# A change to a kernel

A Trainium2 kernel in raw Bass. Each change is traced through the code before it is run; then its result is given, and at the end why.

## The inputs

From the reference program:

~~~python
kernel_name = 'mk_adaln_d1_jaxref_r4_26d60f'
~~~

The reference program's inputs, by name, type and shape:

~~~text
L0_attn_X: float32 [2, 1024, 512]
L0_attn_W_in: float32 [512, 1536]
L0_attn_b_in: float32 [1536]
L0_attn_W_out: float32 [512, 512]
L0_attn_b_out: float32 [512]
L0_attn_gamma: float32 [512]
L0_attn_beta: float32 [512]
L0_ffn_gate_w: float32 [512, 8]
L0_ffn_w_gate: float32 [8, 512, 352]
L0_ffn_w_up: float32 [8, 512, 352]
L0_ffn_w_down: float32 [8, 352, 512]
L0_ffn_sw_gate: float32 [512, 704]
L0_ffn_sw_up: float32 [512, 704]
L0_ffn_sw_down: float32 [704, 512]
L0_c: float32 [2, 512]
L0_wmod: float32 [512, 3072]
~~~

## The kernel

This version passes the check below. Parts that the changes do not touch are left out, as marked.

~~~python
import numpy as np
import concourse.bass as bass
from concourse import mybir
from contextlib import ExitStack
F32, F32R, I32 = mybir.dt.float32, mybir.dt.float32r, mybir.dt.int32
ALU, ACT, AX = mybir.AluOpType, mybir.ActivationFunctionType, mybir.AxisListType
P = 128
B, S, D = 2, 1024, 512
T = B * S
NT = T // P
NB = NT // B
GT = 4
GN = GT * P
NG = T // GN
DC = D // P
Q4 = P // 4
ROT = D // 2
EPS = 1e-5
E, H, HS = 8, 352, 704
SM = [min(P, HS - P * m) for m in range(-(-HS // P))]
RM = [min(P, H - P * m) for m in range(-(-H // P))]
NS, NR = len(SM), len(RM)
CT = 5
CAP = (CT - 1) * P + P // 2
CR = [min(P, CAP - P * j) for j in range(CT)]
ROUNDS = -(-T // CAP)
MORE = 2 * T // (CAP + 1)
ENTRIES = E + MORE + (E + MORE) % 2
COLS = ENTRIES * CT
# ... lines 30 to 35 stand in the diff
BY_VECTOR = ("c1", "mod", "qbias", "a0", "a1")
SLOT_A = {1: ["s1"], 2: ["sin_b"], 3: ["q0"], 4: ["q2"]}
SLOT_B = {0: ["sin_a", "cos_a"], 1: ["c1"], 2: ["cos_b"], 3: ["q1"], 4: ["q3"], 5: ["mod"], 6: ["qbias"], 9: ["a0"]}
def build(nc, X, W_in, b_in, W_out, b_out, gamma, beta, gate_w, w_gate, w_up, w_down,
          sw_gate, sw_up, sw_down, c, wmod, cos_t, sin_t, out):
# ... lines 41 to 46 left out
    with ctx:
        ctx.enter_context(nc.allow_non_contiguous_dma(reason="vectors of a few hundred values"))
        def sem(name):
            return ctx.enter_context(nc.semaphore(name))
        def region(stack):
            return lambda name, shape, dt=F32: stack.enter_context(nc.sbuf_tensor(name, shape, dt))
        sb = region(ctx)
# ... lines 54 to 60 stand in the diff
            al("xt_head", [P, NG // 2, 2 * DC * GN])
            slots = al("slots", [P, 4, 4 * D])
# ... lines 63 to 69 stand in the diff
            ksb = al("ksb", [P, 2, D])
            tq = al("tq", [P, 2, D])
# ... lines 72 to 90 left out
        bc_s = sb("bc_s", [P, B, D])
        bc_c = sb("bc_c", [P, B, D])
# ... lines 93 to 96 left out
        bc_sb, bc_cb, bc_g = bc_s, bc_gb, bc_c
# ... lines 98 to 171 left out
        with ExitStack() as routing:
# ... lines 173 to 178 left out
            both = al("both", [P, NT, E])
# ... lines 180 to 188 left out
        ewst = sb("ewst", [P, 2, NR * D])
# ... lines 190 to 193 left out
        with ExitStack() as one_hot_phase:
            al = region(one_hot_phase)
            hot_row = al("hot_row", [P, HOTS, P], F32R)
            hot_col = al("hot_col", [P, HOTS, 3, COLS], F32R)
            iota_c = al("iota_c", [P, max(P, COLS)])
# ... lines 199 to 204 stand in the diff
        early = slots[:, 0:2, :].rearrange("p s (h n) -> p (s h) n", h=2)
        rawkv = [slots[:, 2 + i, :].rearrange("p (k n) -> p k n", k=DC) for i in range(2)]
        cos, sin = slots[:, 0, 0:S], slots[:, 0, S:2 * S]
        MOD_SLOT = (2, 3, 1, 0)
        bank = [ctx.enter_context(nc.psum_tensor(f"bank{i}", [P, GN], F32)) for i in range(8)]
        T_BANKS, K_BANKS, V_BANKS, W_BANK, MISC_BANK = (0, 1), (2, 4), (3, 5), 6, 7
# ... lines 211 to 216 stand in the diff
            return bank[(6, 7, 0)[t % 3] if t < NT - GT else (6, 7)[t % 2]]
        consts, marks = sem("consts"), sem("marks")
        c_in, small_in, brow_in = sem("c_in"), sem("small_in"), sem("brow_in")
        early_in = [sem(f"early_in{k}") for k in range(DC)]
# ... lines 221 to 227 stand in the diff
        mod_rows, mod_out = sem("mod_rows"), sem("mod_out")
        ga_in, sb_in, cb_in, gb_in = sem("ga_in"), sem("sb_in"), sem("cb_in"), sem("gb_in")
# ... lines 230 to 258 left out
        s_down_mm, s_row = sem("s_down_mm"), sem("s_row")
# ... lines 260 to 262 left out
        ew_hi, ew_lo = sem("ew_hi"), sem("ew_lo")
        gi_ready, si_ready, picked_in = sem("gi_ready"), sem("si_ready"), [sem(f"picked_in{i}") for i in range(2)]
# ... lines 265 to 277 stand in the diff
            j = t % GT
            return xt[:, t // GT, part, :, j * P:(j + 1) * P]
# ... lines 280 to 283 left out
        def _(sp):
            def load_shared_in(k):
                at, full = slice(k * P, (k + 1) * P), HS - SM[-1]
                sp.dma_start(sgraw[:, k, 0:HS], sw_gate[at, :]).then_inc(sg_in[k], 16)
                sp.dma_start(sgraw[:, k, UP_LAST:UP_COL], sw_up[at, full:HS]).then_inc(sg_in[k], 16)
                sp.dma_start(sgraw[:, k, UP_COL:], sw_up[at, 0:full]).then_inc(sg_in[k], 16)
            def load_shared_down():
                full = (NS - 1) * P
                sp.dma_start(sdraw[:, 0:NS - 1, :], sw_down[0:full, :].rearrange("(k p) n -> p k n", p=P))\
                    .then_inc(sd_in, 16)
                for at in (0, SM[-1]):
                    sp.dma_start(sdraw[at:at + SM[-1], NS - 1, :], sw_down[full:HS, :]).then_inc(sd_in, 16)
            def load_x(n):
                if n >= GT:
                    sp.wait_ge(x_read, n - GT + 1)
# ... lines 299 to 305 stand in the diff
                                 src[2 * h * P:2 * (h + 1) * P, :].rearrange("(k p) n -> p k n", k=2)).then_inc(arrives, 16)
            def spread_mod(v, dst, arrives):
                sp.dma_start(dst[:, :, :], mod_d[:, v * D:(v + 1) * D].partition_broadcast(P)).then_inc(arrives, 16)
            for k in range(DC):
                sp.dma_start(early[:, k, :], wmod[k * P:(k + 1) * P, 0:2 * D]).then_inc(early_in[k], 16)
# ... lines 311 to 348 left out
            for v, part in enumerate((1, 0, 0, 1)):
                sp.dma_start(mod_d[:, v * D:(v + 1) * D], mrow[Q4 * v:Q4 * v + B, part, :]).then_inc(mod_out, 16)
# ... lines 351 to 383 left out
            def store_s(t):
                sp.wait_ge(s_row, t + 1)
# ... lines 386 to 388 left out
            def load_expert(w, par, pieces=range(3)):
                e = w if isinstance(w, int) else nc.sync.value_load(ent[0:1, bass.ds(w, 1)], min_val=0, max_val=E - 1)
                before = None if isinstance(w, int) else [sp.snap(3 * w + q - 1) for q in range(3)]
                for q in pieces:
                    slot = (par + q) % 2
# ... lines 394 to 397 left out
                    if q < 2:
                        src = (w_gate, w_up)[q][bass.ds(e, 1), :, :].rearrange("e (k p) n -> p (e k) n", p=P)
                        dst = ewst[:, slot, 0:DC * H].rearrange("p (k n) -> p k n", k=DC)
                        sp.dma_start(dst, src).then_inc(ew_in[q], 16)
                    else:
                        full = H // P
                        dst = ewst[:, slot, 0:full * D].rearrange("p (k n) -> p k n", k=full)
                        src = w_down[bass.ds(e, 1), 0:full * P, :].rearrange("e (k p) n -> p (e k) n", p=P)
                        sp.dma_start(dst, src).then_inc(ew_in[q], 16)
# ... lines 407 to 428 left out
        def _(pool):
# ... lines 430 to 498 left out
            def gather(w, par):
                pool.tensor_copy(gi[:, par, :], gidx[:, bass.ds(w * CT, CT)]).then_inc(gi_ready, 1)
                pool.wait_ge(gi_ready, w + 1)
                if not isinstance(w, int):
                    pool.wait_ge(rt_mm, CT * (w - 1))
# ... lines 504 to 510 left out
            def scatter(u, par):
                pool.tensor_copy(si[:, par, :], tab[:, bass.ds(u * CT, CT)]).then_inc(si_ready, 1)
                pool.wait_ge(si_ready, u + 1)
                for j in range(CT):
                    pool.wait_ge(y_ready, CT * u + j + 1 + 1)
                    pool.nop(nofuse=True)
                    pool.indirect_dma_start(out=out, out_offset=bass.IndirectOffsetOnAxis(ap=si[0:CR[j], par, j:j + 1], axis=0),
                                            in_=y[0:CR[j], j, :], in_offset=None, compute_op=ALU.add).then_inc(y_out, 16)
                pool.wait_ge(y_out, 16 * CT * (u + 1))
# ... lines 520 to 539 left out
        def _(act):
            def shared_in_hi(k):
                act.wait_ge(sg_in[k], 48)
                nc.scalar.activation(sgu[:, 0, k, :], sgraw[:, k, :], ACT.Copy).then_inc(sg_hi, 1)
            def shared_down_hi(half):
                act.wait_ge(sd_in, 48)
                at = slice(half * NS // 2, (half + 1) * NS // 2)
                nc.scalar.activation(sd[:, 0, at, :], sdraw[:, at, :], ACT.Copy).then_inc(sd_hi, 1)
# ... lines 548 to 552 left out
            def bias_row_hi(i):
                act.wait_ge(bias_mm, i + 1)
                nc.scalar.activation((bk, bv)[i][:, :], bank[(W_BANK, MISC_BANK)[i]][:, :], ACT.Copy).then_inc(bias_hi, 1)
# ... lines 556 to 561 left out
            def tokens_hi(t):
# ... lines 563 to 565 left out
                nc.scalar.activation(tokens(t, 0), chunked(bank[T_BANKS[t % 2]][:, :]), ACT.Copy).then_inc(t_hi, 1)
            def k_row(t):
# ... lines 568 to 570 left out
                nc.scalar.activation(ksb[:, t % 2, :], bank[K_BANKS[t % 2]][:, :], ACT.Copy).then_inc(k_copied, 1)
# ... lines 572 to 582 left out
            def read_misc(name):
# ... lines 584 to 590 left out
                else:
                    half = slice(0, GT) if name[-1] == "a" else slice(GT, NB)
# ... lines 593 to 598 left out
            def a_rows(b):
                act.wait_ge(w_mm, NB * (b + 1))
                nc.scalar.activation(arow[:, b, :], bank[W_BANK][:, b * ROT:(b + 1) * ROT], ACT.Copy).then_inc(arow_ready, 1)
            def scaled_q(b, k):
# ... lines 603 to 608 left out
                nc.scalar.activation(swq[:, 0, k, :], wqT[:, k, :], ACT.Copy, scale=a_col[:, b, k:k + 1]).then_inc(swq_hi, 1)
            act.wait_ge(c_in, 16 * B)
            nc.scalar.activation(scT[:, :, :], cT[:, :, :], ACT.Silu)
            nc.scalar.activation(scw[:, :, :, :], cT[:, :, :].unsqueeze(3).to_broadcast([P, DC, B, Q4 // B]),
                                 ACT.Silu).then_inc(sc_ready, 1)
            act.wait_ge(first_mm, 1)
            nc.scalar.activation(mrow[:, 0, :], bank[MISC_BANK][:, :], ACT.Copy).then_inc(first_row, 1)
            act.wait_ge(spread_mm, 1)
            nc.scalar.activation(bc_s[:, 0, :], bank[K_BANKS[0]][:, :], ACT.Copy).then_inc(s0_ready, 1)
# ... lines 618 to 627 left out
            for t in range(NT):
# ... lines 629 to 643 left out
                if t in (7, 8):
                    act.wait_ge(wo_in, 32)
                    for k in (2 * (t - 7), 2 * (t - 7) + 1):
                        nc.scalar.activation(wo[:, 0, k, :], rawo[:, k, :], ACT.Copy).then_inc(wo_hi, 1)
# ... lines 648 to 656 left out
            def m_block_hi(b, i):
                act.wait_ge(m32_ready, DC * b + i + 1)
                nc.scalar.activation(mw[:, b, 0, i, :], m32[:, i, :], ACT.Copy).then_inc(m_hi, 1)
# ... lines 660 to 664 left out
            def tokens2_hi(t):
# ... lines 666 to 673 left out
                nc.scalar.activation(tokens(t, 0), src, ACT.Copy).then_inc(t2_hi, 1)
            def read_parts(g):
# ... lines 676 to 678 left out
                nc.scalar.activation(turned, bank[PART_BANK][:, 0:P], ACT.Copy).then_inc(parts_read, 1)
            def s_silu_of(g, m):
# ... lines 681 to 687 left out
                nc.scalar.activation(gbuf[n % 3][0:r, :], bank[gate_banks(g, m)[0]][0:r, :], ACT.Silu).then_inc(s_silu, 1)
            def s_hi_of(g, m):
# ... lines 690 to 694 left out
                nc.scalar.activation(gtS[0:r, m, 0, :], gbuf[n % 3][0:r, :], ACT.Copy).then_inc(s_hi, 1)
# ... lines 696 to 700 left out
            nc.scalar.activation(bh[:, :], junk[:, :], ACT.Copy).then_inc(bh_hi, 1)
# ... lines 702 to 720 left out
            def shared(g):
# ... lines 722 to 729 left out
                s_hi_of(g, NS - 1)
                if not g:
# ... lines 732 to 748 stand in the diff
                    act.wait_ge(rt_mm, CT * w + s + 1)
                    src = bank[RT_BANKS[(par + s) % 2]]
                    if s < DC:
                        nc.scalar.activation(ht[par][:, 0, s, 0:GN], src[:, :], ACT.Copy).then_inc(rt_hi, 1)
                    else:
                        nc.scalar.activation(ht[par][:, 0, :, GN:CAP], chunked(src[:, :])[:, :, 0:CR[-1]],
                                             ACT.Copy).then_inc(rt_hi, 1)
            def select_gb(u, par, j):
                if j == 0:
                    act.wait_ge(wc_ready, u + 1)
# ... lines 759 to 773 stand in the diff
                    act.wait_ge(down_mm, CT * u + 1)
                nc.scalar.activation(gtR[0:r, 0, m, half * HALF:(half + 1) * HALF], gbuf[c % 3][0:r, 0:HALF],
                                     ACT.Copy)\
                    .then_inc(r_hi, 1)
# ... lines 778 to 789 left out
            picked_hi(0, 0, range(CT))
# ... lines 791 to 795 left out
            nc.scalar.preload_act_table(ACT.Silu)
            def pair(first, last):
                for par in range(2):
# ... lines 799 to 806 stand in the diff
                        for j in GB_AT[c]:
# ... lines 808 to 810 left out
                    r_hi_of(u, par, 2 * NR - 1)
                    if ahead:
                        picked_hi(u + 1, 1 - par, ROWS_AT[2 * NR - 1])
# ... lines 814 to 819 left out
        def _(dve):
# ... lines 821 to 825 left out
            def shared_in_lo(k):
                dve.wait_ge(sg_hi, k + 1)
                dve.tensor_tensor(sgu[:, 1, k, :], sgraw[:, k, :], sgu[:, 0, k, :].bitcast(F32), ALU.subtract)\
                    .then_inc(sg_lo, 1)
            def shared_down_lo(half):
                dve.wait_ge(sd_hi, half + 1)
                at = slice(half * NS // 2, (half + 1) * NS // 2)
                dve.tensor_tensor(sd[:, 1, at, :], sdraw[:, at, :], sd[:, 0, at, :].bitcast(F32), ALU.subtract)\
# ... lines 834 to 861 left out
            def tokens_lo(t):
                dve.wait_ge(t_hi, t + 1)
                dve.tensor_tensor(tokens(t, 1), chunked(bank[T_BANKS[t % 2]][:, :]), tokens(t, 0).bitcast(F32),
                                  ALU.subtract).then_inc(t_lo, 1)
            def weights_lo(i, chunks=range(DC)):
                for k in chunks:
                    dve.wait_ge(w_hi, DC * i + k + 1)
                    dve.scalar_tensor_tensor(wkv[:, 1, i, k, :], rawkv[i][:, k, :], gb_col[:, 0, k:k + 1],
                                             wkv[:, 0, i, k, :].bitcast(F32), ALU.mult, ALU.subtract).then_inc(w_lo, 1)
            def bias_rows(i):
                dve.wait_ge(bias_hi, i + 1)
                dve.scalar_tensor_tensor((bk, bv)[i][:, :], (bk, bv)[i][:, :].bitcast(F32), nodd[:, :],
                                         bank[(W_BANK, MISC_BANK)[i]][:, :], ALU.mult, ALU.add).then_inc(bias_ready, 1)
# ... lines 875 to 895 left out
            def read_misc(name):
                src = bank[MISC_BANK]
                dve.wait_ge(misc_mm, MISC.index(name) + 1)
                if name == "c1":
                    dve.tensor_scalar_add(bc_c[:, 1, :], src[:, :], 1.0).then_inc(misc_read, 1)
                elif name == "qbias":
                    dve.wait_ge(bias_in, 32)
                    dve.tensor_tensor(q_col[:, 0, :], src[:, 0:DC], b_col[:, :], ALU.add).then_inc(misc_read, 1)
# ... lines 904 to 911 left out
                else:
                    value, gate = mrow[:, 0, :], mrow[:, 1, :]
# ... lines 914 to 924 left out
            def scaled_q_lo(b, k):
                dve.wait_ge(swq_hi, DC * b + k + 1)
                dve.scalar_tensor_tensor(swq[:, 1, k, :], wqT[:, k, :], a_col[:, b, k:k + 1],
                                         swq[:, 0, k, :].bitcast(F32), ALU.mult, ALU.subtract).then_inc(swq_lo, 1)
# ... lines 929 to 984 left out
            def y_bias(b):
                at = slice(0, P) if b == 0 else slice(Q4, 2 * Q4)
# ... lines 987 to 991 left out
            def y_bias_rows():
                dve.wait_ge(bh_hi, 1)
                dve.scalar_tensor_tensor(bh[:, :], bh[:, :].bitcast(F32), nodd[:, :], junk[:, :],
                                         ALU.mult, ALU.add).then_inc(bh_ready, 1)
            def residual_part(t):
                n, b = NT + t, t // NB
                dve.wait_ge(xh_ready, t + 1)
                dve.scalar_tensor_tensor(u[:, t % 2, :], bc_g[:, b, :], std1[:, t:t + 1], xring[:, n % GT, :],
                                         ALU.add, ALU.mult).then_inc(x_read, 1)
            def second_rows(t):
# ... lines 1002 to 1006 left out
                dve.scalar_tensor_tensor(rows[:, j, :], u[:, t % 2, :], mv1[:, t, 0:1], bank[Y_BANKS[t % 2]][:, :],
                                         ALU.add, ALU.add).then_inc(x2_ready, 1)
                dve.wait_ge(x2_ready, t + 1)
                statistics(rows[:, j, :], mv2[:, t, :], ve[:, 2, t:t + 1], ve3_ready)
            def ffn_rows(t):
# ... lines 1012 to 1018 left out
                dve.scalar_tensor_tensor(hx[:, j, :], hx[:, j, :], rs[:, 2, t:t + 1], bc_sb[:, b, :],
                                         ALU.mult, ALU.add).then_inc(h2_ready, 1)
            def tokens2_lo(t):
                dve.wait_ge(t2_hi, t + 1)
                dve.tensor_tensor(tokens(t, 1), chunked(bank[T2_BANKS[t % 2]][:, :]), tokens(t, 0).bitcast(F32),
                                  ALU.subtract).then_inc(t2_lo, 1)
            def s_mul_of(g, m):
# ... lines 1026 to 1028 left out
                up = bank[gate_banks(g, m)[0]][r:P, :] if r == P // 2 else bank[gate_banks(g, m)[1]][0:r, :]
                dve.tensor_tensor(gbuf[n % 3][0:r, :], gbuf[n % 3][0:r, :], up, ALU.mult)\
                    .then_inc(s_mul, 1)
            def s_lo_of(g, m):
# ... lines 1033 to 1035 left out
                to = gtS[:, m, 1, :] if r == P else gtS[r:P, m, 0, :]
# ... lines 1037 to 1048 left out
            for b in range(B):
                last = dve.tensor_tensor(bc_g[:, b, :], bc_c[:, b, :], bc_ga[:, b, :], ALU.mult)
# ... lines 1051 to 1078 left out
            def one_hots(first, n):
                for i in range(first, min(first + n, PAIRS)):
                    k, t, at = i // NT, i % NT, i % HOTS
                    if i >= HOTS:
                        dve.wait_ge(hot_mm, i - HOTS + 1)
                    col = sl[:, k, t, :]
# ... lines 1085 to 1108 left out
            def shared_rows(g, tiles=range(GT)):
                b = g // (NG // B)
                for j in tiles:
# ... lines 1112 to 1115 left out
                    dve.tensor_tensor(xrow[:, t % 2, :], xrow[:, t % 2, :], srow[:, t % 2, :], ALU.add).then_inc(s_row, 1)
# ... lines 1117 to 1131 left out
            def second_score():
                top(1)
                dve.tensor_tensor(both[:, :, :], oh[:, 0, :, :], oh[:, 1, :, :], ALU.add).then_inc(both_ready, 1)
# ... lines 1135 to 1140 left out
            def slot_counts():
# ... lines 1142 to 1147 left out
                step, at = 1, 1
                while step < NT:
# ... lines 1150 to 1152 left out
                    at, step = 3 - at, 2 * step
                assert at == 1
            def slot_entries():
# ... lines 1156 to 1160 left out
                while step < E:
                    to = 2 if was == 1 else 1
# ... lines 1163 to 1177 left out
                dve.tensor_scalar(loops[:, 1:2], cntf[:, 1:2], 2.0, E - 2.0, ALU.mult, ALU.add).then_inc(loops_ready, 1)
            def slots():
# ... lines 1180 to 1192 left out
                for r in range(2, ROUNDS):
                    link(dve.scalar_tensor_tensor(flat(rd), flat(rr), float(CAP * r), flat(rd), ALU.is_ge, ALU.add))
                link(dve.scalar_tensor_tensor(flat(rr), flat(rd), -float(CAP), flat(rr), ALU.mult, ALU.add))
                link(dve.tensor_single_scalar(flat(qq), flat(rr), float(P), ALU.is_ge))
                for r in range(2, CT):
                    link(dve.scalar_tensor_tensor(flat(qq), flat(rr), float(P * r), flat(qq), ALU.is_ge, ALU.add))
                link(dve.scalar_tensor_tensor(flat(rr), flat(qq), -float(P), flat(rr), ALU.mult, ALU.add))
                link(dve.tensor_scalar(flat(sl), flat(ix), float(CT), float(E * CT), ALU.mult, ALU.add))
                link(dve.tensor_tensor(flat(rd), flat(rd), flat(ahead), ALU.add))
                link(dve.scalar_tensor_tensor(flat(sl), flat(rd), float(CT), flat(sl), ALU.mult, ALU.add))
                link(dve.tensor_tensor(flat(sl), flat(sl), flat(qq), ALU.add))
                link(dve.tensor_copy(flat(wt_hi), flat(wt)))
                dve.tensor_tensor(flat(wt_lo), flat(wt), flat(wt_hi).bitcast(F32), ALU.subtract).then_inc(slots_ready, 1)
                dve.wait_ge(slots_ready, 1)
            def columns():
# ... lines 1208 to 1212 left out
                link(dve.tensor_tensor(wf, wf, src[:, 2, :], ALU.add))
                link(dve.scalar_tensor_tensor(w01[:, 0, :], idf[:, :], 0.0, tab[:, :], ALU.is_equal, ALU.mult))
                link(dve.tensor_tensor(idf[:, :], idf[:, :], w01[:, 0, :], ALU.add))
                link(dve.tensor_scalar_add(idf[:, :], idf[:, :], -1.0))
                dve.tensor_copy(tab[:, :], idf[:, :])
                dve.tensor_scalar_min(gidx[:, :], idf[:, :], float(T - 1))
                link(dve.scalar_tensor_tensor(w01[:, 0, :], idf[:, :], float(S), wf, ALU.is_lt, ALU.mult))
# ... lines 1220 to 1235 stand in the diff
                    dve.wait_ge(rt_hi, CT * w + s + 1)
                    src = bank[RT_BANKS[(par + s) % 2]][:, :]
                    at = (slice(s, s + 1), slice(0, GN)) if s < DC else (slice(0, DC), slice(GN, CAP))
                    src = src.rearrange("p (k t) -> p k t", k=1) if s < DC else chunked(src)[:, :, 0:CR[-1]]
                    dve.tensor_tensor(ht[par][:, 1, at[0], at[1]], src, ht[par][:, 0, at[0], at[1]].bitcast(F32),
                                      ALU.subtract).then_inc(rt_lo, 1)
            def turn_columns(w, par):
                dve.tensor_copy(wc[:, par, :, :], w01[:, :, bass.ds(w * CT, CT)]).then_inc(wc_ready, 1)
            def select_gb(u, par, j):
# ... lines 1245 to 1258 stand in the diff
                    .then_inc(r_lo, 1)
            def expert_rows(u, j, par):
                dve.wait_ge(down_mm, CT * u + j + 1 + 1)
                dve.wait_ge(gsel_ready, CT * u + j + 1)
# ... lines 1263 to 1265 left out
                dve.tensor_tensor(y[0:r, j, :], bank[DOWN_BANKS[(par + j) % 2]][0:r, :], gsel[0:r, j, :], ALU.mult)\
                    .then_inc(y_ready, 1)
# ... lines 1268 to 1293 left out
            for s in range(CT):
# ... lines 1295 to 1304 left out
            def pair(first, last):
                for par in range(2):
# ... lines 1307 to 1313 stand in the diff
                            expert_lo(u + 1, 1 - par, EW_AT[c])
# ... lines 1315 to 1318 left out
                    r_lo_of(u, 2 * NR - 1)
                    if ahead:
                        picked_lo(u + 1, 1 - par, ROWS_AT[2 * NR - 1])
# ... lines 1322 to 1325 left out
                    for j in range(CT):
# ... lines 1327 to 1331 left out
        def _(pe):
            def product3(dst, a, b, first, last):
                nc.tensor.matmul(dst, a[0], b[0], start=first, stop=False)
                nc.tensor.matmul(dst, a[0], b[1], start=False, stop=False)
                return nc.tensor.matmul(dst, a[1], b[0], start=False, stop=last)
# ... lines 1337 to 1346 left out
            def spread_row(to, b, i):
                at = b * Q4 // B
                return nc.tensor.matmul(bank[to][:, :], rowsel[:, at:at + 1].to_broadcast([P, P]), mrow[:, i, :],
                                        start=True, stop=True)
            def bias_row(i):
                to = bank[(W_BANK, MISC_BANK)[i]]
# ... lines 1353 to 1367 left out
            def kv_matmul(t, i):
                to = bank[(K_BANKS, V_BANKS)[i][t % 2]][:, :]
# ... lines 1370 to 1373 left out
                for k in range(DC):
                    if t == 0:
                        pe.wait_ge(w_lo, DC * i + k + 1)
                    product3(to, [tokens(t, s)[:, k, :] for s in range(2)], [wkv[:, s, i, k, :] for s in range(2)],
# ... lines 1378 to 1380 left out
                nc.tensor.matmul(to, pairs4[:, :].to_broadcast([P, P]), (bk, bv)[i][:, :], start=False, stop=True)\
                    .then_inc((k_mm, v_mm)[i], 1)
            def misc(name):
                n = MISC.index(name)
                to = bank[W_BANK if name == "cos_a" else MISC_BANK]
# ... lines 1386 to 1391 left out
                elif name[0:3] in ("sin", "cos"):
                    src = cos if name[0] == "s" else sin
                    pe.wait_ge(sincos if name[0] == "s" else sinsq, 1)
                    for j in range(GT):
                        at = (j + (GT if name[-1] == "b" else 0)) * P
                        last = nc.tensor.transpose(to[:, j * P:(j + 1) * P], src[:, at:at + P], ident[:, :])
                elif name == "qbias":
                    for m in range(DC):
                        for k in range(DC):
                            last = nc.tensor.matmul(to[:, m:m + 1], q_columns(k, m), gb_col[:, 1, k:k + 1],
                                                    start=k == 0, stop=k == DC - 1)
                elif name[0] == "q":
                    pe.wait_ge(wq_in, 32)
# ... lines 1405 to 1412 stand in the diff
                                                    slots[:, MOD_SLOT[k], v * D:(v + 1) * D],
                                                    start=k == 0, stop=k == DC - 1)
                else:
# ... lines 1416 to 1418 left out
                    for two in range(2):
                        nc.tensor.matmul(to[:, 0:2], arow[:, b, two:ROT:2], asel[:, 2 * two:2 * two + 2],
                                         start=two == 0, stop=two == 1)
                    for half in range(2):
                        last = nc.tensor.matmul(to[:, 2 + half:3 + half], arow[:, b, half * P:(half + 1) * P],
# ... lines 1424 to 1427 left out
            def weighted_sums(t):
                b, at = t // NB, t % 2
# ... lines 1430 to 1433 left out
                parts = (prod[:, at, D:], prod[:, at, ROT:D], tq[:, at, ROT:], tq[:, at, 0:ROT])
                for k, part in enumerate(parts):
                    last = nc.tensor.matmul(quarter(bank[W_BANK], k)[:, b * ROT:(b + 1) * ROT],
                                            wtok[:, t:t + 1].to_broadcast([P, Q4]), part,
# ... lines 1438 to 1488 left out
            def shared_gate_up(g, chunks=range(NS)):
                for m in chunks:
# ... lines 1491 to 1501 left out
                    gate, up = gate_banks(g, m)
# ... lines 1503 to 1523 left out
            def shared_down(g, pairs=range(GT // 2)):
                for pair in pairs:
                    for chunks in (range(NS - 1), range(NS - 1, NS)):
                        for j in (2 * pair, 2 * pair + 1):
                            t = GT * g + j
                            if chunks[0] == 0 and t >= 3:
                                pe.wait_ge(s_row, t - 2 if t < NT - GT else t - 1)
                            for m in chunks:
                                if j == 0 or m == NS - 1:
                                    pe.wait_ge(s_lo, NS * g + m + 1)
                                part = slice(j * P, (j + 1) * P)
                                if m < NS - 1:
                                    product3(s_down_bank(t)[:, :], [gtS[:, m, s, part] for s in range(2)],
                                             [sd[:, s, m, :] for s in range(2)], m == 0, False)
                                else:
                                    for s in range(2):
                                        last = nc.tensor.matmul(s_down_bank(t)[:, :], gtS[:, m, 0, part], sd[:, s, m, :],
# ... lines 1541 to 1547 left out
            def turn_rows(w, par, steps):
                for s in steps:
                    if s == 0:
                        if isinstance(w, int):
                            pe.wait_ge(cols_ready, 1)
                        pe.wait_ge(picked_in[par], 8 * CT * (w + 2 - par))
                    if not isinstance(w, int) or s >= 2:
                        pe.wait_ge(rt_lo, CT * w + s - 1)
                    for i in range(DC):
                        j, k = (i, s) if s < DC else (DC, i)
                        last = nc.tensor.transpose(bank[RT_BANKS[(par + s) % 2]][:, i * P:(i + 1) * P],
                                                   picked[par][:, j, k * P:(k + 1) * P], ident[:, :])
# ... lines 1560 to 1576 stand in the diff
            def expert_down(u, par):
                pe.wait_ge(ew_lo, 3 * u + 3)
                for j in range(CT):
                    if j == 0:
                        pe.wait_ge(r_lo, 2 * NR * u + NR + 1)
                    if j == 2:
# ... lines 1583 to 1592 stand in the diff
                if t >= 2:
# ... lines 1594 to 1596 left out
                for k in range(DC):
                    product3(to, [tokens(t, s)[:, k, :] for s in range(2)], [mw[:, b, s, k, :] for s in range(2)],
# ... lines 1599 to 1601 left out
                nc.tensor.matmul(to, pair1[:, b:b + 1].to_broadcast([P, P]), bh[:, :], start=False, stop=True)\
# ... lines 1603 to 1693 left out
~~~

## The check

Each version is built for the chip and then run in the instruction-level simulator with its race detector on. The run must end, and the outputs must be finite and agree with the reference within bounds. A version can fail by a data race, a semaphore race, a deadlock, NaN or inf, wrong values, a read of memory that it has not written, or a refusal by the build. The simulator fills memory that was never written with NaN and refuses most reads of bytes that still belong to an earlier tile. The race detector takes semaphore waits and drains, with what follows from them, as order. Queue order serves between TensorE's matmuls and transposes, except in the row-tile case below; on another engine it does not order a compute instruction's write after an earlier compute instruction's read, whatever the distance. It also counts as data races, when nothing orders them, two engines on one PSUM bank and 32-partition quadrant, reads included; two matmuls from different row tiles of one tiling mode into one bank and quadrant; and two Pool instructions in which different Q7 cores both read or both write the same 16 partitions, the cores being counted from each operand's start partition. A wait on an engine's compute instruction covers its earlier compute instructions. Most reads of SBUF or PSUM bytes last written under another tensor's name are refused, padding included.

## Change 1, to the kernel above

~~~diff
--- before.py
+++ after.py
@@ -30,6 +30,11 @@
 PAIRS = 2 * NT
 HOTS = 3
 HALF = CAP // 2
+WHOLE = H // P * P
+LAST = H - WHOLE
+EXTRA = P - LAST
+REST = LAST - EXTRA
+M_OF = (NR - 1,) + tuple(range(NR - 1))
 EW = 2 * DC * H + NR * D
 Y_CHUNKS = {8: 0, 10: 1, 12: 2, 14: 3}
 MISC = ["sin_a", "cos_a", "s1", "c1", "sin_b", "cos_b", "q0", "q1", "q2", "q3", "mod", "qbias", "a0", "a1"]
@@ -54,7 +59,7 @@
         with ExitStack() as r_phase:
             al = region(r_phase)
             picked0 = al("picked0", [P, CT, D])
-            ew0 = al("ew0", [P, 2, EW], F32R)
+            ew0 = al("ew0", [P, 2 * EW], F32R)
             ht0 = al("ht0", [P, 2, DC, CAP], F32R)
         with ExitStack() as start:
             al = region(start)
@@ -63,7 +68,7 @@
         xt = sb("xt", [P, NG, 2, DC, GN], F32R)
         with ExitStack() as r_phase:
             al = region(r_phase)
-            ew1 = al("ew1", [P, 2, EW], F32R)
+            ew1 = al("ew1", [P, 2 * EW], F32R)
             picked1 = al("picked1", [P, CT, D])
         with ExitStack() as a_phase:
             al = region(a_phase)
@@ -199,6 +204,7 @@
             id1 = al("id1", [P, NT])
         hx = sb("hx", [P, GT, D])
         gbuf = [bc_s[:, 0, :], bc_c[:, 0, :], bc_ga[:, 1, :]]
+        both_g, both_u = bc_s[:, 1, 0:HALF], bc_c[:, 1, 0:HALF]
         turned = lg[:, :, :].rearrange("p t e -> p (t e)")
         wt, rr, sl, wt_lo = [turned[:, 2 * NT * i:2 * NT * (i + 1)].rearrange("p (k t o) -> p k t o", k=2, o=1)
                              for i in range(4)]
@@ -211,6 +217,7 @@
         M_BANKS, H_BANKS = ((0, 1, 2, 3), (4, 5, 0, 1)), (7, 6)
         Y_BANKS, T2_BANKS, LG_BANK, PART_BANK = (2, 3), (6, 7), 1, 0
         GATE_BANKS, UP_BANKS, DOWN_BANKS, RT_BANKS = (2, 4), (3, 5), (6, 7), (0, 1)
+        REST_BANKS = DOWN_BANKS
         def gate_banks(g, m):
             return (GATE_BANKS[m % 2], UP_BANKS[m % 2]) if g or m >= DC else (GATE_BANKS[1], UP_BANKS[1])
         def s_down_bank(t):
@@ -221,7 +228,7 @@
         kv_in = [sem(f"kv_in{i}") for i in range(2)]
         table_in, gw_in, wq_in, wo_in = sem("table_in"), sem("gw_in"), sem("wq_in"), sem("wo_in")
         bias_in, bout_in = sem("bias_in"), sem("bout_in")
-        mod_in = [sem(f"mod_in{k}") for k in range(DC)]
+        mod_in = sem("mod_in")
         x_in = [sem(f"x_in{j}") for j in range(GT)]
         sg_in = [sem(f"sg_in{k}") for k in range(DC)]
         sd_in = sem("sd_in")
@@ -265,13 +272,23 @@
         wc_ready, gs_ready, gsel_ready = sem("wc_ready"), sem("gs_ready"), sem("gsel_ready")
         rt_mm, rt_hi, rt_lo = sem("rt_mm"), sem("rt_hi"), sem("rt_lo")
         gu_mm, r_silu, r_mul, r_hi, r_lo = sem("gu_mm"), sem("r_silu"), sem("r_mul"), sem("r_hi"), sem("r_lo")
+        r_sum, u_sum, r_both = sem("r_sum"), sem("u_sum"), sem("r_both")
         down_mm, y_ready, y_out, added = sem("down_mm"), sem("y_ready"), sem("y_out"), sem("added")
         ew, ht, picked = (ew0, ew1), (ht0, ht1), (picked0, picked1)
         TURN_AT = [(0, 0, 1), (0, NS - 1, 0), (0, NS - 1, 1), (1, 0, 2), (1, 0, 3)]
         EW_AT = {0: 0, 1: 1, 3: 2}
         ROWS_AT = [(), (0, 1), (), (2, 3), (), (4,)]
         GB_AT = [(), (), (0,), (), (1, 2), (3,), (4,)]
-        EW_PART = [(0, DC * H), (DC * H, 2 * DC * H), (2 * DC * H, EW)]
+        PACKED, EW_DOWN = 4 * DC * WHOLE, 4 * DC * H
+        def whole_columns(ew, s, q):
+            at = (2 * s + q) * DC * WHOLE
+            return ew[:, at:at + DC * WHOLE].rearrange("p (k n) -> p k n", k=DC)
+        def packed_columns(ew):
+            return ew[:, PACKED:EW_DOWN].rearrange("p (k n) -> p k n", k=DC)
+        def down_columns(ew, s, r, at, n):
+            return ew[0:r, EW_DOWN + s * NR * D + at:EW_DOWN + s * NR * D + at + n]
+        def raw_columns(slot):
+            return ewst[:, slot, 0:DC * H].rearrange("p (k n) -> p k n", k=DC)
         def tile_rows(ap, t):
             return ap[t * P:(t + 1) * P, :]
         def tokens(t, part):
@@ -299,7 +316,7 @@
                 sp.dma_start(xring[:, n % GT, :], tile_rows(X, n % NT)).then_inc(x_in[n % GT], 16)
             def load_mod(k):
                 dst = slots[:, MOD_SLOT[k], :]
-                sp.dma_start(dst, wmod[k * P:(k + 1) * P, 2 * D:6 * D]).then_inc(mod_in[k], 16)
+                sp.dma_start(dst, wmod[k * P:(k + 1) * P, 2 * D:6 * D]).then_inc(mod_in, 16)
             def load_square(dst, src, arrives):
                 for h in range(2):
                     sp.dma_start(dst[:, 2 * h:2 * h + 2, :],
@@ -732,17 +749,19 @@
                     read_parts(NG - 1)
                     shared_down_hi(1)
             def expert_hi(w, par, q):
-                lo, hi = EW_PART[q]
                 slot = (par + q) % 2
                 act.wait_ge(ew_in[q], (16 if q < 2 else 32) * (w + 1))
                 if not isinstance(w, int):
                     act.wait_ge(down_mm, CT * (w - 1) + 1)
                 if q < 2:
-                    nc.scalar.activation(ew[par][:, 0, lo:hi], ewst[:, slot, 0:hi - lo], ACT.Copy).then_inc(ew_hi, 1)
+                    raw = raw_columns(slot)
+                    nc.scalar.activation(whole_columns(ew[par], 0, q), raw[:, :, 0:WHOLE], ACT.Copy)
+                    nc.scalar.activation(packed_columns(ew[par])[:, :, q * P:q * P + LAST], raw[:, :, WHOLE:H], ACT.Copy)\
+                        .then_inc(ew_hi, 1)
                     return
                 full = H // P * D
-                nc.scalar.activation(ew[par][:, 0, lo:lo + full], ewst[:, slot, 0:full], ACT.Copy)
-                nc.scalar.activation(ew[par][0:RM[-1], 0, lo + full:hi], ewst[0:RM[-1], slot, full:NR * D], ACT.Copy)\
+                nc.scalar.activation(down_columns(ew[par], 0, P, 0, full), ewst[:, slot, 0:full], ACT.Copy)
+                nc.scalar.activation(down_columns(ew[par], 0, RM[-1], full, D), ewst[0:RM[-1], slot, full:NR * D], ACT.Copy)\
                     .then_inc(ew_hi, 1)
             def picked_hi(w, par, steps):
                 for s in steps:
@@ -759,15 +778,24 @@
                     act.wait_ge(y_ready, CT * u + 1)
                 nc.scalar.activation(gsel[:, j, :], bc_gb[:, 1, :], ACT.Copy, scale=wc[:, par, 1, j:j + 1])\
                     .then_inc(gs_ready, 1)
+            def r_both_of(u, c):
+                act.wait_ge(gu_mm, 2 * NR * u + c + 1)
+                act.wait_ge(r_mul, 2 * NR * u + max(c - 2, 0) + 1)
+                for dst, banks in ((both_g, GATE_BANKS), (both_u, UP_BANKS)):
+                    nc.scalar.activation(dst, bank[banks[c % 2]][:, 0:HALF], ACT.Copy).then_inc(r_both, 1)
             def r_silu_of(u, par, c):
-                half, m = divmod(c, NR)
+                half, m = c // NR, M_OF[c % NR]
                 r = RM[m]
-                act.wait_ge(gu_mm, 2 * NR * u + c + 1)
-                act.wait_ge(r_lo, 2 * NR * u + max(c - 2, 0) + 1)
-                nc.scalar.activation(gbuf[c % 3][0:r, 0:HALF], bank[GATE_BANKS[c % 2]][0:r, 0:HALF], ACT.Silu)\
-                    .then_inc(r_silu, 1)
+                gate = bank[GATE_BANKS[c % 2]][0:r, 0:HALF]
+                if m == NR - 1:
+                    act.wait_ge(r_sum, 2 * u + half + 1)
+                    gate = gbuf[c % 3][0:r, 0:HALF]
+                else:
+                    act.wait_ge(gu_mm, 2 * NR * u + c + 1)
+                    act.wait_ge(r_lo, 2 * NR * u + max(c - 2, 0) + 1)
+                nc.scalar.activation(gbuf[c % 3][0:r, 0:HALF], gate, ACT.Silu).then_inc(r_silu, 1)
             def r_hi_of(u, par, c):
-                half, m = divmod(c, NR)
+                half, m = c // NR, M_OF[c % NR]
                 r = RM[m]
                 act.wait_ge(r_mul, 2 * NR * u + c + 1 + 1)
                 if c == 0:
@@ -799,8 +827,12 @@
                     u = first + par
                     ahead = not (last and par)
                     for c in range(2 * NR):
+                        if M_OF[c % NR] == NR - 1:
+                            r_both_of(u, c)
+                            if c:
+                                r_hi_of(u, par, c - 1)
                         r_silu_of(u, par, c)
-                        if c:
+                        if c and M_OF[c % NR] < NR - 1:
                             r_hi_of(u, par, c - 1)
                         if ahead and c in EW_AT:
                             expert_hi(u + 1, 1 - par, EW_AT[c])
@@ -1220,16 +1252,22 @@
                 link(dve.scalar_tensor_tensor(wf, idf[:, :], float(S), wf, ALU.is_ge, ALU.mult))
                 dve.drain().then_inc(cols_ready, 1)
             def expert_lo(w, par, q):
-                lo, hi = EW_PART[q]
                 slot = (par + q) % 2
                 dve.wait_ge(ew_hi, 3 * w + q + 1)
-                parts = [(P, lo, hi, 0)]
-                if q == 2:
+                if q < 2:
+                    raw, packed = raw_columns(slot), packed_columns(ew[par])
+                    dve.tensor_tensor(whole_columns(ew[par], 1, q), raw[:, :, 0:WHOLE],
+                                      whole_columns(ew[par], 0, q).bitcast(F32), ALU.subtract)
+                    dve.tensor_tensor(packed[:, :, q * P + LAST:(q + 1) * P], raw[:, :, H - EXTRA:H],
+                                      packed[:, :, q * P + REST:q * P + LAST].bitcast(F32), ALU.subtract)
+                    last = dve.tensor_tensor(packed[:, :, 2 * P + q * REST:2 * P + (q + 1) * REST],
+                                             raw[:, :, WHOLE:WHOLE + REST],
+                                             packed[:, :, q * P:q * P + REST].bitcast(F32), ALU.subtract)
+                else:
                     full = H // P * D
-                    parts = [(P, lo, lo + full, 0), (RM[-1], lo + full, hi, full)]
-                for r, a, z, at in parts:
-                    last = dve.tensor_tensor(ew[par][0:r, 1, a:z], ewst[0:r, slot, at:at + z - a],
-                                             ew[par][0:r, 0, a:z].bitcast(F32), ALU.subtract)
+                    for r, at, n in ((P, 0, full), (RM[-1], full, D)):
+                        last = dve.tensor_tensor(down_columns(ew[par], 1, r, at, n), ewst[0:r, slot, at:at + n],
+                                                 down_columns(ew[par], 0, r, at, n).bitcast(F32), ALU.subtract)
                 last.then_inc(ew_lo, 1)
             def picked_lo(w, par, steps):
                 for s in steps:
@@ -1245,14 +1283,27 @@
                 dve.wait_ge(gs_ready, CT * u + j + 1)
                 dve.scalar_tensor_tensor(gsel[:, j, :], bc_gb[:, 0, :], wc[:, par, 0, j:j + 1], gsel[:, j, :],
                                          ALU.mult, ALU.add).then_inc(gsel_ready, 1)
-            def r_mul_of(u, c):
-                half, m = divmod(c, NR)
+            def summed(dst, both, at, par, c):
+                rest = bank[REST_BANKS[(par + c // NR) % 2]]
+                dve.tensor_tensor(dst[0:REST, 0:HALF], both[0:REST, 0:HALF], rest[at:at + REST, 0:HALF], ALU.add)
+                return dve.tensor_tensor(dst[REST:LAST, 0:HALF], both[REST:LAST, 0:HALF], both[LAST:P, 0:HALF], ALU.add)
+            def r_mul_of(u, c, par):
+                half, m = c // NR, M_OF[c % NR]
                 r = RM[m]
+                up = bank[UP_BANKS[c % 2]]
+                if m == NR - 1:
+                    dve.wait_ge(r_lo, 2 * NR * u + max(c - 2, 0) + 1)
+                    dve.wait_ge(r_both, 4 * u + 2 * half + 1)
+                    summed(gbuf[c % 3], both_g, 0, par, c).then_inc(r_sum, 1)
+                    dve.wait_ge(r_both, 4 * u + 2 * half + 2)
+                    up = both_u
+                    summed(up, up, REST, par, c).then_inc(u_sum, 1)
+                    dve.wait_ge(u_sum, 2 * u + half + 1)
                 dve.wait_ge(r_silu, 2 * NR * u + c + 1)
-                dve.tensor_tensor(gbuf[c % 3][0:r, 0:HALF], gbuf[c % 3][0:r, 0:HALF], bank[UP_BANKS[c % 2]][0:r, 0:HALF], ALU.mult)\
+                dve.tensor_tensor(gbuf[c % 3][0:r, 0:HALF], gbuf[c % 3][0:r, 0:HALF], up[0:r, 0:HALF], ALU.mult)\
                     .then_inc(r_mul, 1)
             def r_lo_of(u, c):
-                half, m = divmod(c, NR)
+                half, m = c // NR, M_OF[c % NR]
                 r, at = RM[m], slice(half * HALF, (half + 1) * HALF)
                 dve.wait_ge(r_hi, 2 * NR * u + c + 1)
                 dve.tensor_tensor(gtR[0:r, 1, m, at], gbuf[c % 3][0:r, 0:HALF], gtR[0:r, 0, m, at].bitcast(F32), ALU.subtract)\
@@ -1307,7 +1358,7 @@
                     u = first + par
                     ahead = not (last and par)
                     for c in range(2 * NR):
-                        r_mul_of(u, c)
+                        r_mul_of(u, c, par)
                         if c:
                             r_lo_of(u, c - 1)
                         if ahead and c in EW_AT:
@@ -1405,8 +1456,7 @@
                     for k in range(DC):
                         last = nc.tensor.transpose(to[:, k * P:(k + 1) * P], q_columns(k, int(name[1])), ident[:, :])
                 elif name == "mod":
-                    for k in range(DC):
-                        pe.wait_ge(mod_in[k], 16)
+                    pe.wait_ge(mod_in, 16 * DC)
                     for k in range(DC):
                         for v in range(4):
                             last = nc.tensor.matmul(to[Q4 * v:Q4 * v + B, :], scT[:, k, :],
@@ -1560,17 +1610,35 @@
                     last.then_inc(rt_mm, 1)
             def expert_gate_up(u, par, ahead=True):
                 for c in range(2 * NR):
-                    half, m = divmod(c, NR)
+                    half, m = c // NR, M_OF[c % NR]
                     r, at = RM[m], slice(half * HALF, (half + 1) * HALF)
                     if c == 0:
                         pe.wait_ge(rt_lo, CT * u + CT)
                         pe.wait_ge(ew_lo, 3 * u + 2)
-                    pe.wait_ge(r_mul, 2 * NR * u + max(c - 1, 0) + 1)
-                    for i, to in enumerate((GATE_BANKS, UP_BANKS)):
+                    if c > 1 and M_OF[c % NR - 2] == NR - 1:
+                        pe.wait_ge(r_both, 4 * u + 2 * half + 2)
+                    else:
+                        pe.wait_ge(r_mul, 2 * NR * u + max(c - 1, 0) + 1)
+                    tok = [ht[par][:, s, :, at] for s in range(2)]
+                    if m == NR - 1:
+                        packed = packed_columns(ew[par])
+                        for i, to in enumerate((GATE_BANKS, UP_BANKS)):
+                            for k in range(DC):
+                                for part in ((0, 1), (1, 0))[k > 0]:
+                                    n = r if part else P
+                                    nc.tensor.matmul(bank[to[c % 2]][0:n, 0:HALF], packed[:, k, i * P:i * P + n], tok[part][:, k, :],
+                                                     start=k == 0 and not part, stop=k == DC - 1 and not part)
+                        pe.wait_ge(s_row, NT)
+                        pe.wait_ge(y_ready, CT * u + 1)
                         for k in range(DC):
-                            col = (i * DC + k) * H + m * P
-                            last = product3(bank[to[c % 2]][0:r, 0:HALF], [ew[par][:, s, col:col + r] for s in range(2)],
-                                            [ht[par][:, s, k, at] for s in range(2)], k == 0, k == DC - 1)
+                            last = nc.tensor.matmul(bank[REST_BANKS[(par + half) % 2]][:, 0:HALF], packed[:, k, 2 * P:3 * P],
+                                                    tok[0][:, k, :], start=k == 0, stop=k == DC - 1)
+                    else:
+                        for i, to in enumerate((GATE_BANKS, UP_BANKS)):
+                            for k in range(DC):
+                                last = product3(bank[to[c % 2]][0:r, 0:HALF],
+                                                [whole_columns(ew[par], s, i)[:, k, m * P:m * P + r] for s in range(2)],
+                                                [tok[s][:, k, :] for s in range(2)], k == 0, k == DC - 1)
                     last.then_inc(gu_mm, 1)
                     if ahead:
                         turn_rows(u + 1, 1 - par, ROWS_AT[c])
@@ -1583,10 +1651,10 @@
                         pe.wait_ge(r_lo, 2 * NR * (u + 1) + 1)
                     pe.wait_ge(y_ready, CT * u + max(j - 1, 0) + 1)
                     for m in range(NR):
-                        r, col = RM[m], 2 * DC * H + m * D
+                        r = RM[m]
                         last = product3(bank[DOWN_BANKS[(par + j) % 2]][0:CR[j], :],
                                         [gtR[0:r, s, m, j * P:j * P + CR[j]] for s in range(2)],
-                                        [ew[par][0:r, s, col:col + D] for s in range(2)], m == 0, m == NR - 1)
+                                        [down_columns(ew[par], s, r, m * D, D) for s in range(2)], m == 0, m == NR - 1)
                     last.then_inc(down_mm, 1)
             def y_matmul(t):
                 b, to = t // NB, bank[Y_BANKS[t % 2]][:, :]
~~~

### Trace

1. Hunks in order.
 - Constants WHOLE, LAST, EXTRA, REST and M_OF are added.
 - `ew0`/`ew1` go from `[P, 2, EW]` to `[P, 2 * EW]`.
 - `both_g`/`both_u` alias `bc_s[:, 1, 0:HALF]` and `bc_c[:, 1, 0:HALF]`.
 - `REST_BANKS = DOWN_BANKS` (6, 7).
 - `mod_in` becomes one semaphore, for load and wait. `r_sum`, `u_sum`, `r_both` are new.
 - Column helpers are added; `expert_hi`/`expert_lo` write the packed layout.
 - `r_both_of` is new. `r_silu_of`, `r_hi_of`, `r_mul_of`, `r_lo_of` take m from M_OF, and `summed` is added.
 - `expert_gate_up` gets a packed branch and new waits; `expert_down` uses `down_columns`.

2. Sizes. H = 352 gives WHOLE 256, LAST 96, EXTRA 32, REST 64, NR 3, RM [128, 128, 96] and M_OF (2, 0, 1). CAP = 576 and HALF = 288. EW = 2816 + 1536 = 4352, so the tile has 8704 columns. PACKED = 4*4*256 = 4096 and EW_DOWN = 5632. The packed area is 1536 = 4 × 384, and down ends at 5632 + 2*1536 = 8704. The layout fits exactly, with no growth.

3. Is every packed column written before use? Per k, ACT writes hi at [0,96) and [128,224). DVE writes lo of the last 32 columns at [96,128) and [224,256), and lo of the first 64 at [256,320) and [320,384). All 384 are covered. The hi operands for lo are `q*P+64 : q*P+96` and `q*P : q*P+64`, matching raw columns 320:352 and 256:320. `ew_lo >= 3u+2` covers q = 0 and 1. Contents are right.

4. Arithmetic of the packed product. For n = 128, hi(96)|lo(32) times tok[0] starts the group. For n = 96, hi times tok[1] is added. At k = 0 the order is part 0 then 1; afterwards it is 1 then 0, so the stop falls on the full-width matmul at k = 3. The third matmul gives gate-lo rows 0..63 and up-lo rows 64..127. `summed` adds rest rows to 0..63 and rows 96..127 to rows 64..95. The three products are complete, so values would be right.

5. Are the rest banks free? For u with par, c = 0 uses bank DOWN[par] and c = 3 uses DOWN[1-par]. `pe.wait_ge(y_ready, CT * u + 1)` allows for the initial increment that `CT * u + j + 1 + 1` elsewhere implies, so it means all rows of u-1 were read. `s_row >= NT` frees the shared path. Later, down j = 0 waits `r_lo >= 6u+4`, which is `r_lo_of(u, 2)`. DVE issues that after `r_mul_of(u, 3, par)`, and a wait covers the engine's earlier instructions, so the c = 3 sums are finished before j = 0 or 1 writes. Ordered.

6. Gate and up banks. c = 1 waits r_mul 6u+1, so all of u-1 is finished. c = 2 waits `r_both >= 4u+2`, so both copies of banks 2 and 3 are done. c = 3 waits r_mul 6u+3 (c = 1 finished), c = 4 waits 6u+4 (c = 2 finished), and c = 5 waits r_both 4u+4, the copies of c = 3. Every bank's reader is covered.

7. `both_g`, `both_u` and `gbuf[0]`. ACT at c = 0 waits r_mul 6u+1, and at c = 3 r_mul 6u+2, so the multiply that read `both_u` has completed; the sums precede it on DVE. `gbuf[0]` is rewritten by DVE after r_lo 6u+1 or 6u+2, whose instruction itself waited on r_hi. ACT's Silu waits r_sum 2u+half+1. The `both_u` multiply waits u_sum. The older uses of `bc_s[:, 1]` in `ffn_rows` and of `bc_c[:, 1]` in `residual_part` feed the tokens, so they lie before expert work; the exact first-pass wait is in omitted lines.

8. Could the new order deadlock around c = 3? PE needs r_mul of c = 1. ACT then does `r_both_of(3)`, `r_hi_of(2)` (needs r_mul of 2) and `r_silu_of(3)` (needs r_sum). DVE does r_mul(2), r_lo(1), the c = 3 sums, then the multiply, which waits for Silu. r_hi(1) was issued by ACT at c = 2. Nothing waits on a later item: no cycle.

9. `mod_in`. Four DMAs increment one semaphore. The Trainium skill's page on DMA bandwidth and descriptors warns that partial counts are ambiguous when DMAs share one semaphore. Here the wait is for 64, the full total, so it can only be met by all four.

10. Operand legality of `summed`. The first instruction has `both[0:REST]` in SBUF and `rest[at:at+REST]` in PSUM, start 0 or 64. Only one tensor is from PSUM, and only one is in SBUF, so this is legal. The second is `dve.tensor_tensor(dst[REST:LAST, 0:HALF], both[REST:LAST, 0:HALF], both[LAST:P, 0:HALF], ALU.add)`. With numbers the inputs are `both[64:96]` and `both[96:128]`. Is either in PSUM? `both_g` is a view of `bc_s`, and `both_u` a view of `bc_c`, both made with `sb(...)`; the ACT copy put them in SBUF. So one `tensor_tensor` has two SBUF inputs starting at partitions 64 and 96, in quadrants 2 and 3.

11. Does anything permit that? The Trainium skill's VectorE page says the compiler back end compares the start partitions of the SBUF inputs of `tensor_tensor` and refuses the instruction (NCC_IBIR297) when they differ. The same page models a hang for such an instruction with a later one. The output's start partition is not in that comparison. The older `s_mul_of` takes its shifted operand `bank[...][r:P, :]` from PSUM, so it is outside that rule; the new line is not. It is emitted for both gate and up, in every half, with static addresses, so no schedule avoids it.

12. Remaining operands. `packed` and `raw` differences all start at partition 0. `down_columns` starts at 0. The gate, up and rest matmul outputs start at 0 with 128 or 96 rows and 288 fp32 columns in one bank. These are legal.

13. Weighing. Layout, values, bank reuse and waits close on the printed lines. The one fault found is the second instruction of `summed`, and it is met at build time, before any simulated run. The forecast is a refusal by the build for SBUF inputs at partitions 64 and 96. The remaining doubt is whether this build applies the back end's comparison.

Verdict before the run: the build refuses it (chance of passing: 12 in 100).

### Result

The version passed the check. It also gave the right result on a Trainium2 chip.

## Why change 1 passed

A near version failed with a data race:

~~~text
PsumBankConflict: PSUM bank conflict (core 0): PE WRITE(bank7) and the earlier DVE READ(bank7) both use PSUM bank 7, partitions 0-31, and nothing orders them: the earlier instruction is DVE instruction #768 and engine PE is only synchronized with DVE instructions through #767.
Prior Instruction I-3652 : DVE TensorTensor wait:S[gsel_ready]>=R[DVE_tmp_3621] out=[dt.float32@y_set+1536:[[2560, 128], [1, 512]]] in=[dt.float32@bank7_set:[[512, 128], [1, 512]], dt.float32@gsel_set+1536:[[2560, 128], [1, 512]]] op=AluOpType.mult  update:S[y_ready]++1
[cut]
~~~

From that version to this one:

~~~diff
--- before.py
+++ after.py
@@ -1630,4 +1630,5 @@
                                                      start=k == 0 and not part, stop=k == DC - 1 and not part)
                         pe.wait_ge(s_row, NT)
+                        pe.wait_ge(y_ready, CT * u + 1)
                         for k in range(DC):
                             last = nc.tensor.matmul(bank[REST_BANKS[(par + half) % 2]][:, 0:HALF], packed[:, k, 2 * P:3 * P],
~~~

The place most likely to break is the new third matmul, which borrows the down banks. In the near version, the first half of an odd expert (par 1, c = 0) writes `bank[REST_BANKS[(par + half) % 2]]`, which is bank 7. The message's DVE read is `expert_rows` at j = 3 (`y_set+1536`, `gsel_set+1536`), reading bank 7 for an expert with par 0; the colliding write is likely that c = 0 matmul of the next expert.

PE's last wait on those rows is `pe.wait_ge(y_ready, CT * u + max(j - 1, 0) + 1)` at j = 4, value 5u+4. Because of the initial increment it covers rows 0 to 2 only. The c = 0 wait on `r_mul` covers only multiplies issued before the rows. Row 3 is therefore unordered.

The added `pe.wait_ge(y_ready, CT * u + 1)`, in the next expert's terms, asks for all five rows of the one before. The PSUM page and the message state the deciding rule: two engines on one bank and quadrant need an order.

In the other direction, down j = 0 and 1 are held by `r_lo` at 6u+4. DVE issues `r_lo_of(u, 2)` after both c = 3 sums.

The trace in hindsight. The forecast was wrong. Steps 10 and 11 read the operands correctly: `both[REST:LAST, 0:HALF], both[LAST:P, 0:HALF]` start at partitions 64 and 96, in SBUF. Step 11 then took the VectorE page's NCC_IBIR297 comparison as applying to this build. The build accepted the instruction and the chip ran it, so page and result disagree here; nothing printed explains why.

Step 11 also named the page's hang model without evaluating it. That model presumes such instructions can reach a chip. After the gate sum, the next DVE instruction's first SBUF input starts at partition 0, not 64, so it is held and ends the exposure. After the up sum comes `dve.wait_ge(u_sum, 2 * u + half + 1)`. By the page's trn2 clause neither can hang.

Step 12's "These are legal" covers the rest and stands. Step 5 closed the near version's race correctly, though it did not work out that bank 7 at row 3 was the pair at risk. The other recounts hold.

To carry over. When a change borrows a PSUM bank from another phase, count which of that phase's last readers the borrowing engine has already waited for. When a VectorE instruction has two SBUF inputs in different quadrants, run the held and hang conditions on its neighbours as well as noting the page's refusal.
